# Stacked graph-network layers over a 5120-node adjacency matrix

A Trainium2 kernel in raw Bass, and a series of changes to it. Each change is traced through the code, then its result is given.

The kernel makes seven sweeps over a 10 by 10 grid of 512 by 512 adjacency blocks, and `plan` fixes the order of all block steps, slot loads and squares when the kernel is built. The sync queue loads blocks into eight reused slots and keeps the ten diagonal blocks; TensorE multiplies each block with feature tiles into `acc` for this sweep and `acc_next` for the next, and projects each finished chunk into `nat`. ScalarE squares blocks and copies the blocks of sweep 0 that TensorE turns by transposes, VectorE forms row sums, copies, saves partial sums and finishes the layer arithmetic, and GpSimd computes the reciprocal square roots. Counting semaphores such as `steps_done`, `acc_copied`, `projected`, `x_ready` and `partial_saved` order the engines, and each slot's reload waits for the last step of its earlier buffer.

## The inputs

The reference program's inputs, by name, type and shape:

~~~text
x: float32 [5120, 64]
adj: float32 [5120, 5120]
L0_gnn_W_u: float32 [64, 64]
L0_gnn_diag_u: float32 [2048]
L0_gnn_par_u: float32 [2]
L0_gnn_W_i: float32 [64, 64]
L0_gnn_diag_i: float32 [3072]
L0_gnn_par_i: float32 [2]
L0_gnn_ln_gamma: float32 [64]
L0_gnn_ln_beta: float32 [64]
L1_gnn_W0: float32 [64, 64]
L1_gnn_b0: float32 [64]
L1_gnn_W1: float32 [64, 64]
L1_gnn_b1: float32 [64]
L1_gnn_W2: float32 [64, 64]
L1_gnn_b2: float32 [64]
L2_gnn_t: float32 [1]
L3_gnn_W: float32 [64, 128]
~~~

## The kernel

This version passes the check below.

~~~python
import concourse.bass as bass
from concourse import mybir
from contextlib import ExitStack
N = 5120
D = 64
P = 128
C = 512
NC = N // C
TC = C // P
NT = N // P
USERS = 2048
EPS = 1e-5
SLOTS = 8
BLOCK = TC * C
THIS, NEXT, BOTH, TURN = 0, 1, 2, 3
SWEEPS = 7
UP, DOWN = list(range(NC)), list(range(NC))[::-1]
ORDER = {0: UP, 1: UP, 2: DOWN, 3: UP, 4: DOWN, 5: UP, 6: [0, 9, 1, 8, 2, 7, 3, 6, 5, 4]}
MATRIX = {0: "A", 1: "A", 2: "W", 3: "W", 4: "W", 5: "A", 6: "A", 7: None}
LAG = {1: 2, 2: 3, 3: 3, 4: 2, 5: 3, 6: 0}
LAG_SQUARE = 2
SETTLED = 4
EARLY = (6, 7, 8, 9)
EARLY_LOADS = {(1, 6): 9, (2, 1): 8, (2, 5): 7, (3, 1): 6}
KEPT_LOADS = {(0, 3): 0, (0, 4): 1, (0, 6): 2, (1, 1): 3, (1, 4): 4, (2, 3): 5, (3, 3): 6, (4, 3): 7, (5, 3): 8, (6, 3): 9}
W_USER, W_ITEM, W_L1_0, W_L1_1, W_L1_2, W_SELF, W_NEIGH, W_EYE = range(8)
PROJECT = {0: W_EYE, 1: W_EYE, 2: W_L1_0, 3: W_L1_1, 4: W_L1_2, 5: W_EYE, 6: W_NEIGH}
V_GAMMA, V_BETA, V_B0, V_B1, V_B2 = range(5)
OPERAND = {0: 0, 1: 2, 2: 0, 3: 1, 4: 2, 5: 1, 6: 0, 7: 2}
RESIDUAL = {1: 1, 4: 0, 5: 1, 6: 0}
X_BUF = 1
def blocks_of(s):
    order = ORDER[s]
    for k, i in enumerate(order):
        done, ahead = order[:k], order[k + 1:]
        if s == 0:
            js = list(range(NC))
        elif s == 1:
            js = [i] + ahead[::-1] + done
        elif s < SWEEPS - 1:
            js = [i] + done
        else:
            js = list(range(i, NC))
        yield k, i, js, done if 0 < s < SWEEPS - 1 else []
def plan():
    steps, bufs, issue, turns = [], [], [], []
    def add(s, k, i, j, part, source, buf=None, turn=None, squared=False):
        steps.append(dict(sweep=s, I=i, J=j, part=part, n=s * NC + k, source=source, buf=buf, turn=turn,
                          squared=squared))
        q = len(steps) - 1
        if buf is not None:
            bufs[buf]["last"] = q
            bufs[buf].setdefault("use", q)
            of = bufs[buf].get("of")
            if of is not None:
                bufs[of]["last"] = max(bufs[of].get("last", 0), q)
    def load(s, i, j):
        bufs.append(dict(kind="load", s=s, I=i, J=j))
        issue.append(("slot", len(bufs) - 1))
        return len(bufs) - 1
    early = {}
    for k, i, js, _ in blocks_of(0):
        turned = [i] + ([0] if i in EARLY else [])
        natural = [j for j in js if j not in turned]
        waiting = []
        for at, j in enumerate(natural):
            buf = load(0, i, j)
            if (k, at) in KEPT_LOADS:
                issue.append(("kept", KEPT_LOADS[k, at]))
            if (k, at) in EARLY_LOADS:
                col = EARLY_LOADS[k, at]
                early[col] = load(1, 0, col)
            add(0, k, i, j, THIS, "slot", buf)
            if at in (1, 4) and turned:
                j = turned.pop(0)
                turns.append(dict(I=j, J=i, buf=None if j == i else early[i]))
                turn = len(turns) - 1
                turns[turn]["step"] = len(steps)
                add(0, k, i, j, TURN, "kept" if j == i else "slot", turns[turn]["buf"], turn)
                waiting.append((at + 2, j, turn))
            if waiting and waiting[0][0] == at:
                _, j, turn = waiting.pop(0)
                add(0, k, i, j, THIS, "turned", turn=turn)
    for s in range(1, SWEEPS):
        this_w, next_w = MATRIX[s] == "W", MATRIX[s + 1] == "W"
        lag, at = [], 0
        def due():
            while lag and at >= lag[0][0]:
                lag.pop(0)[1]()
        for k, i, js, shared in blocks_of(s):
            for j in js:
                kept = i == j
                if s == 1 and i == 0 and j in early:
                    own = early[j]
                else:
                    own = None if kept else load(s, i, j)
                here = "kept" if kept else "slot"
                both = j in shared and this_w == next_w and k >= SETTLED
                next_first = j in shared and this_w and not next_w and k >= SETTLED
                if both:
                    add(s, k, i, j, BOTH, here, own, squared=this_w)
                elif next_first:
                    add(s, k, i, j, NEXT, here, own)
                    lag.append((at + LAG_SQUARE, lambda k=k, i=i, j=j, own=own: add(s, k, i, j, THIS, "slot", own, squared=True)))
                else:
                    this = own
                    if this_w and not (own is not None and next_w):
                        bufs.append(dict(kind="square", of=own, I=i))
                        this = len(bufs) - 1
                    if k >= SETTLED and this_w and not next_w:
                        lag.append((at + LAG_SQUARE, lambda k=k, i=i, j=j, this=this: add(s, k, i, j, THIS, "slot", this, squared=True)))
                    else:
                        add(s, k, i, j, THIS, "slot" if this is not None else here, this, squared=this_w)
                    if j in shared:
                        lag.append((at + LAG[s], lambda k=k, i=i, j=j, own=own: add(s, k, i, j, NEXT, "slot", own, squared=next_w)))
                due()
                at += 1
        at += NC * NC
        due()
    ends = {}
    for q, st in enumerate(steps):
        if st["part"] != TURN:
            for part in ((THIS, NEXT) if st["part"] == BOTH else (st["part"],)):
                ends.setdefault((st["n"], part), [q, q])[1] = q
    held = [None] * SLOTS
    loads = [0] * SLOTS
    for k, b in enumerate(bufs):
        slot = min(range(SLOTS), key=lambda q: -1 if held[q] is None else bufs[held[q]]["last"])
        b["slot"], b["before"] = slot, held[slot]
        assert b["before"] is None or bufs[b["before"]]["last"] < b["use"]
        held[slot] = k
        loads[slot] += b["kind"] == "load"
        b["loads"] = loads[slot]
    return steps, bufs, issue, turns, ends
def layers_kernel(nc, out, Anat, At, x, weights, vecs, diag, par, eye):
    f32 = mybir.dt.float32
    ALU = mybir.AluOpType
    ACT = mybir.ActivationFunctionType
    AX = mybir.AxisListType
    steps, bufs, issue, turns, ends = plan()
    n_chunks = SWEEPS * NC
    squares, square_of = [], {}
    for k, st in enumerate(steps):
        buf = st["buf"]
        if st["squared"] and buf not in square_of:
            square_of[buf] = len(squares)
            if bufs[buf]["kind"] == "square":
                squares.append((bufs[buf]["of"], st["I"], buf, None))
            else:
                before = [q for q in range(k) if steps[q]["buf"] == buf]
                squares.append((buf, None, buf, before[-1] if before else None))
    def row_chunk(n):
        return ORDER[n // NC][n % NC]
    def result_of(s, i):
        return s * NC + ORDER[s].index(i)
    def needs(st):
        if st["part"] == TURN:
            return -1
        s = st["sweep"] - (st["part"] == THIS)
        return result_of(s, st["J"]) if s >= 0 else -1
    project_after = {}
    for n in range(n_chunks):
        k = ends[n, THIS][1]
        if k + 1 < len(steps) and needs(steps[k + 1]) != n:
            k += 1
        project_after.setdefault(k, []).append(n)
    this_end = {ends[n, THIS][1]: n for n in range(n_chunks)}
    next_end = {q[1]: n for (n, part), q in ends.items() if part == NEXT}
    next_number = {n: m for m, (_, n) in enumerate(sorted(next_end.items()))}
    save_after = {max(k, ends[n, THIS][1]): n for k, n in next_end.items()}
    both_chunk = {st["n"] for st in steps if st["part"] == BOTH}
    rowsum_number = {k: q for q, k in enumerate(k for k, st in enumerate(steps) if st["sweep"] == 0 and st["source"] == "slot" and st["part"] == THIS)}
    rowsum_of_buf = {steps[k]["buf"]: q for k, q in rowsum_number.items()}
    turned_use = {st["turn"]: k for k, st in enumerate(steps) if st["source"] == "turned"}
    def halves(s):
        t, x = OPERAND[s], OPERAND[s + 1]
        low, high = slice(0, D), slice(D, P)
        assert abs(t - x) == 1
        return (t, low, high) if t < x else (x, high, low)
    ctx = ExitStack()
    with ctx:
        def sb(name, shape):
            return ctx.enter_context(nc.sbuf_tensor(name, shape, f32))
        def ps(name, shape):
            return ctx.enter_context(nc.psum_tensor(name, shape, f32))
        def sem(name):
            return ctx.enter_context(nc.semaphore(name))
        slot_sb = [sb(f"slot{q}", [P, TC, C]) for q in range(SLOTS)]
        diag_sb = [sb(f"diagonal{i}", [P, TC, C]) for i in range(NC)]
        feats = sb("features", [P, NT, 3, D])
        feat = [feats[:, :, q, :] for q in range(3)]
        partial = sb("partial", [P, NC, C])
        acc_sb = [sb(f"acc_sb{q}", [P, C]) for q in range(2)]
        w_sb = sb("weights_sb", [P, 8, D])
        v_sb = sb("vectors_sb", [P, 5, D])
        dg_sb = sb("row_scale", [P, NT])
        par_sb = sb("par_sb", [P, 4])
        pp_sb = sb("par_product", [P, 2])
        eye_sb = sb("eye_sb", [P, P])
        spare = sb("rowsums_then_x3T", [P, C])
        rowsum = spare[:, 0:NC * NT].rearrange("p (c t) -> p c t", c=NC)
        rdeg = sb("rdeg", [P, NT])
        h0 = sb("work0", [P, TC, D])
        h1 = sb("work1", [P, TC, D])
        h2 = sb("work2", [P, TC, D])
        s4 = sb("row_sum", [P, TC])
        v4 = sb("row_square_sum", [P, TC])
        r4 = sb("row_rstd", [P, TC])
        minus_half = sb("minus_half", [P, TC])
        xT_sb = partial[0:D, :, :].rearrange("p c n -> p (c n)")
        turned_sb = [partial[:, q * TC:(q + 1) * TC, :] for q in range(2)]
        x3T = spare[0:D, :]
        acc = [ps(f"acc{q}", [P, C]) for q in range(2)]
        acc_next = [ps(f"acc_next{q}", [P, C]) for q in range(2)]
        nat = [ps(f"nat{q}", [P, 2, TC, D]) for q in range(2)]
        tr = [ps(f"transposed{q}", [P, C]) for q in range(2)]
        turn_banks = [acc_next[0], acc_next[1], tr[0], tr[1]]
        slot_loaded = [sem(f"slot{q}_loaded") for q in range(SLOTS)]
        diag_loaded = [sem(f"diagonal{i}_loaded") for i in range(NC)]
        inputs_loaded = sem("inputs_loaded")
        x_loaded = sem("x_loaded")
        x_transposed = sem("x_transposed")
        xT_copied = sem("xT_copied")
        steps_done = sem("steps_done")
        squares_done = sem("squares_done")
        rowsums_done = sem("rowsums_done")
        dense_done = sem("dense_done")
        e_ready = sem("e_ready")
        acc_copied = sem("acc_copied")
        partial_saved = sem("partial_saved")
        projected = sem("projected")
        x_ready = sem("x_ready")
        var_ready = sem("var_ready")
        rstd_ready = sem("rstd_ready")
        exponent_ready = sem("exponent_ready")
        turn_row_done = sem("turn_row_done")
        turn_row_copied = sem("turn_row_copied")
        x3_transposed = sem("x3_transposed")
        x3T_copied = sem("x3T_copied")
        dve_step = sem("dve_step")
        out_stored = sem("out_stored")
        N_INPUTS = 6
        def bcast4(ap):
            return ap.unsqueeze(2).to_broadcast([P, TC, D])
        def vec4(v):
            return v_sb[:, v, :].unsqueeze(1).to_broadcast([P, TC, D])
        dense_banks = [acc[0][:], acc[1][:], nat[0][:].rearrange("p a t d -> p (a t d)"),
                       nat[1][:].rearrange("p a t d -> p (a t d)"), acc_next[0][:]]
        block = ctx.enter_context(nc.Block())
        @block.sync
        def _(sp):
            sp.dma_start(feat[X_BUF], x).then_inc(x_loaded, 16)
            sp.dma_start(eye_sb[:], eye).then_inc(inputs_loaded, 16)
            sp.dma_start(w_sb[0:D], weights).then_inc(inputs_loaded, 16)
            sp.dma_start(w_sb[D:P], weights).then_inc(inputs_loaded, 16)
            sp.dma_start(v_sb[:], vecs).then_inc(inputs_loaded, 16)
            sp.dma_start(dg_sb[:], diag).then_inc(inputs_loaded, 16)
            sp.dma_start(par_sb[:], par).then_inc(inputs_loaded, 16)
            for what, k in issue:
                if what == "kept":
                    sp.dma_start(diag_sb[k][:], At[k, k]).then_inc(diag_loaded[k], 16)
                    continue
                b = bufs[k]
                if b["before"] is not None:
                    sp.wait_ge(steps_done, bufs[b["before"]]["last"] + 1)
                    if b["before"] in rowsum_of_buf:
                        sp.wait_ge(rowsums_done, rowsum_of_buf[b["before"]] + 1)
                source = Anat if b["s"] == 0 else At
                sp.dma_start(slot_sb[b["slot"]][:], source[b["I"], b["J"]]).then_inc(slot_loaded[b["slot"]], 16)
        @block.scalar
        def _(act):
            for g in range(NT // 8):
                for h in range(2):
                    act.wait_ge(x_transposed, 2 * g + h + 1)
                    nc.scalar.copy(xT_sb[:, (2 * g + h) * C:(2 * g + h + 1) * C], turn_banks[(2 * g + h) % 4][0:D, :]).then_inc(xT_copied, 1)
            for t in range(len(turns)):
                if t >= 2:
                    act.wait_ge(steps_done, turned_use[t - 2] + 1)
                for r in range(TC):
                    if r < TC - 1:
                        act.wait_ge(turn_row_done, t * (TC - 1) + r + 1)
                    else:
                        act.wait_ge(steps_done, turns[t]["step"] + 1)
                    at = turns[t]["J"], turns[t]["I"] * TC + r
                    nc.scalar.activation(turned_sb[t % 2][:, r, :], turn_banks[r][:], ACT.Copy,
                                         accum_out=rowsum[:, at[0], at[1]:at[1] + 1]).then_inc(turn_row_copied, 1)
            for src, diag_i, dst, before in squares:
                if src is None:
                    act.wait_ge(diag_loaded[diag_i], 16)
                    source = diag_sb[diag_i]
                else:
                    act.wait_ge(slot_loaded[bufs[src]["slot"]], 16 * bufs[src]["loads"])
                    source = slot_sb[bufs[src]["slot"]]
                if before is not None:
                    act.wait_ge(steps_done, before + 1)
                if dst != src:
                    act.wait_ge(steps_done, bufs[bufs[dst]["before"]]["last"] + 1)
                nc.scalar.activation(slot_sb[bufs[dst]["slot"]][:], source[:], ACT.Square).then_inc(squares_done, 1)
            for c, i in enumerate(ORDER[SWEEPS - 1]):
                act.wait_ge(x_ready, (SWEEPS - 1) * NC + c + 1)
                act.dma_start(out[:, i * TC:(i + 1) * TC, :], feat[OPERAND[SWEEPS]][:, i * TC:(i + 1) * TC, :]).then_inc(out_stored, 16)
            act.wait_ge(out_stored, 16 * NC)
        @block.gpsimd
        def _(pool):
            nc.gpsimd.memset(minus_half[:], -0.5).then_inc(exponent_ready, 1)
            pool.wait_ge(exponent_ready, 1)
            for k in range(5 * NC):
                pool.wait_ge(var_ready, k + 1)
                nc.gpsimd.tensor_tensor(r4[:], v4[:], minus_half[:], ALU.pow).then_inc(rstd_ready, 1)
        @block.tensor
        def _(pe):
            pe.wait_ge(inputs_loaded, 16 * N_INPUTS)
            pe.wait_ge(x_loaded, 16)
            for c in range(NC):
                if c >= 4:
                    pe.wait_ge(xT_copied, c - 3)
                for q in range(TC):
                    last = nc.tensor.transpose(turn_banks[c % 4][0:D, q * P:(q + 1) * P], feat[X_BUF][:, c * TC + q, :], eye_sb[:])
                last.then_inc(x_transposed, 1)
            for g in range(NT // 8):
                pe.wait_ge(xT_copied, 2 * g + 2)
                for q in range(8):
                    t = 8 * g + q
                    w = W_USER if t < USERS // P else W_ITEM
                    last = nc.tensor.matmul(dense_banks[g][:, q * D:(q + 1) * D], xT_sb[:, t * P:(t + 1) * P],
                                            w_sb[0:D, w, :], start=True, stop=True)
                last.then_inc(dense_done, 1)
            pe.wait_ge(e_ready, NT // 8)
            known = 0
            for k, st in enumerate(steps):
                s, n, part = st["sweep"], st["n"], st["part"]
                first = [p for p in (THIS, NEXT) if ends.get((n, p), (None,))[0] == k]
                if needs(st) + 1 > known:
                    known = needs(st) + 1
                    pe.wait_ge(x_ready, known)
                if st["source"] == "kept":
                    pe.wait_ge(diag_loaded[st["J"]], 16)
                    a = diag_sb[st["J"]]
                elif st["source"] == "turned":
                    pe.wait_ge(turn_row_copied, (st["turn"] + 1) * TC)
                    a = turned_sb[st["turn"] % 2]
                else:
                    b = bufs[st["buf"]]
                    a = slot_sb[b["slot"]]
                    if st["squared"]:
                        pe.wait_ge(squares_done, square_of[st["buf"]] + 1)
                    else:
                        pe.wait_ge(slot_loaded[b["slot"]], 16 * b["loads"])
                if part == TURN:
                    for r in range(TC):
                        if st["turn"] > 0:
                            pe.wait_ge(turn_row_copied, (st["turn"] - 1) * TC + r + 1)
                        for q in range(TC):
                            last = nc.tensor.transpose(turn_banks[r][:, q * P:(q + 1) * P], a[:, q, r * P:(r + 1) * P], eye_sb[:])
                        if r < TC - 1:
                            last.then_inc(turn_row_done, 1)
                if THIS in first and n >= 2:
                    pe.wait_ge(acc_copied, n - 1)
                if NEXT in first:
                    m = next_number[n]
                    if m >= 2:
                        pe.wait_ge(partial_saved, m - 1)
                if part == BOTH:
                    low, _, _ = halves(s)
                    bank = acc_next[next_number[n] % 2]
                    for q in range(TC):
                        last = nc.tensor.matmul(bank[:], feats[:, st["J"] * TC + q, low:low + 2, :].rearrange("p b d -> p (b d)"), a[:, q, :],
                                                start=NEXT in first and q == 0, stop=q == TC - 1 and next_end.get(k) == n)
                elif part in (THIS, NEXT):
                    bank = acc[n % 2] if part == THIS else acc_next[next_number[n] % 2]
                    x_op = feat[OPERAND[s + part]]
                    ends_here = (this_end if part == THIS else next_end).get(k) == n
                    if part == THIS and n in both_chunk:
                        ends_here = True
                    for q in range(TC):
                        half = slice(D * (q % 2), D * (q % 2) + D)
                        last = nc.tensor.matmul(bank[half, :], x_op[:, st["J"] * TC + q, :], a[:, q, :],
                                                start=part in first and q < 2, stop=ends_here and q >= 2)
                last.then_inc(steps_done, 1)
                if s == SWEEPS - 1 and THIS in first:
                    if n > (SWEEPS - 1) * NC:
                        pe.wait_ge(x3T_copied, n - (SWEEPS - 1) * NC)
                    for q in range(TC):
                        last = nc.tensor.transpose(tr[0][0:D, q * P:(q + 1) * P], feat[OPERAND[s]][:, st["I"] * TC + q, :], eye_sb[:])
                    last.then_inc(x3_transposed, 1)
                for m in project_after.get(k, []):
                    ms = m // NC
                    pe.wait_ge(acc_copied, m + 1)
                    if m >= 2:
                        pe.wait_ge(x_ready, m - 1)
                    for q in range(TC):
                        last = nc.tensor.matmul(nat[m % 2][:, 0, q, :], acc_sb[m % 2][:, q * P:(q + 1) * P],
                                                w_sb[:, PROJECT[ms], :], start=True, stop=True)
                    if ms == SWEEPS - 1:
                        mc = m - (SWEEPS - 1) * NC
                        pe.wait_ge(x3T_copied, mc + 1)
                        for q in range(TC):
                            last = nc.tensor.matmul(nat[m % 2][:, 1, q, :], x3T[:, q * P:(q + 1) * P],
                                                    w_sb[0:D, W_SELF, :], start=True, stop=True)
                    last.then_inc(projected, 1)
        @block.vector
        def _(dve):
            chain = [0]
            norms = [0]
            def link(ins):
                chain[0] += 1
                ins.then_inc(dve_step, 1)
                dve.wait_ge(dve_step, chain[0])
            V = nc.vector
            def centre(src):
                link(V.tensor_reduce(s4[:], src, AX.X, ALU.add))
                link(V.scalar_tensor_tensor(h1[:], bcast4(s4[:]), -1.0 / D, src, ALU.mult, ALU.add))
                link(V.tensor_tensor(h2[:], h1[:], h1[:], ALU.mult))
                norms[0] += 1
                link(V.tensor_reduce(s4[:], h2[:], AX.X, ALU.add))
                V.tensor_scalar(v4[:], s4[:], D * EPS, None, ALU.add).then_inc(var_ready, 1)
                dve.wait_ge(rstd_ready, norms[0])
            def normed(dst):
                return V.scalar_tensor_tensor(dst, h1[:], float(D) ** 0.5, bcast4(r4[:]), ALU.mult, ALU.mult)
            def finish(n):
                s = n // NC
                i = row_chunk(n)
                rows = slice(i * TC, (i + 1) * TC)
                src = nat[n % 2][:, 0]
                dst = feat[OPERAND[s + 1]][:, rows, :]
                dve.wait_ge(projected, n + 1)
                if s == 0:
                    last = V.tensor_copy(dst, src)
                elif s == 1:
                    centre(src)
                    link(normed(h0[:]))
                    link(V.tensor_tensor(h0[:], h0[:], vec4(V_GAMMA), ALU.mult))
                    link(V.tensor_tensor(h0[:], h0[:], vec4(V_BETA), ALU.add))
                    link(V.scalar_tensor_tensor(h0[:], feat[RESIDUAL[s]][:, rows, :], 2.0, h0[:], ALU.mult, ALU.add))
                    centre(h0[:])
                    last = normed(dst)
                elif s in (2, 3):
                    last = V.tensor_tensor(dst, src, vec4(V_B0 + s - 2), ALU.add)
                elif s == 4:
                    link(V.tensor_tensor(h0[:], src, vec4(V_B2), ALU.add))
                    link(V.tensor_tensor(h0[:], h0[:], feat[RESIDUAL[s]][:, rows, :], ALU.add))
                    centre(h0[:])
                    last = normed(dst)
                elif s == 5:
                    x2 = feat[RESIDUAL[s]][:, rows, :]
                    link(V.tensor_tensor(h0[:], src, x2, ALU.mult))
                    link(V.tensor_reduce(s4[:], h0[:], AX.X, ALU.add))
                    link(V.tensor_scalar(h2[:], x2, 0.9, 1.0, ALU.mult, ALU.add))
                    link(V.scalar_tensor_tensor(h0[:], bcast4(s4[:]), -0.01, h2[:], ALU.mult, ALU.add))
                    centre(h0[:])
                    last = normed(dst)
                else:
                    link(V.tensor_tensor(h0[:], src, bcast4(rdeg[:, rows]), ALU.mult))
                    link(V.tensor_tensor(h0[:], h0[:], nat[n % 2][:, 1], ALU.add))
                    link(V.tensor_tensor(h0[:], h0[:], feat[RESIDUAL[s]][:, rows, :], ALU.add))
                    centre(h0[:])
                    last = normed(dst)
                last.then_inc(x_ready, 1)
                dve.wait_ge(x_ready, n + 1)
            dve.wait_ge(inputs_loaded, 16 * N_INPUTS)
            link(V.tensor_tensor(pp_sb[:], par_sb[:, 0:4:2], par_sb[:, 1:4:2], ALU.mult))
            UT = USERS // P
            link(V.tensor_scalar(dg_sb[:, 0:UT], dg_sb[:, 0:UT], pp_sb[:, 0:1], None, ALU.mult))
            link(V.tensor_scalar(dg_sb[:, UT:NT], dg_sb[:, UT:NT], pp_sb[:, 1:2], None, ALU.mult))
            for g in range(NT // 8):
                rows = slice(8 * g, 8 * g + 8)
                bank = dense_banks[g].rearrange("p (t d) -> p t d", d=D)
                dve.wait_ge(dense_done, g + 1)
                link(V.tensor_tensor(bank, bank, dg_sb[:, rows].unsqueeze(2).to_broadcast([P, 8, D]), ALU.mult))
                V.tensor_tensor(feat[OPERAND[0]][:, rows, :], bank, feat[X_BUF][:, rows, :], ALU.add).then_inc(e_ready, 1)
            dve.wait_ge(e_ready, NT // 8)
            for k, st in enumerate(steps):
                s, n = st["sweep"], st["n"]
                if k in rowsum_number:
                    b = bufs[st["buf"]]
                    dve.wait_ge(slot_loaded[b["slot"]], 16 * b["loads"])
                    V.tensor_reduce(rowsum[:, st["I"], st["J"] * TC:(st["J"] + 1) * TC], slot_sb[b["slot"]][:], AX.X, ALU.add).then_inc(rowsums_done, 1)
                if this_end.get(k) == n:
                    dve.wait_ge(steps_done, k + 1)
                    if n >= 2:
                        dve.wait_ge(projected, n - 1)
                    copy = acc_sb[n % 2]
                    earlier = result_of(s - 1, row_chunk(n)) if s > 0 else None
                    if earlier in next_number:
                        dve.wait_ge(partial_saved, next_number[earlier] + 1)
                        ins = V.tensor_tensor(copy[:], acc[n % 2][:], partial[:, row_chunk(n), :], ALU.add)
                    else:
                        ins = V.tensor_copy(copy[:], acc[n % 2][:])
                    if n in both_chunk:
                        link(ins)
                        mine = halves(s)[1]
                        ins = V.tensor_tensor(copy[mine, :], copy[mine, :], acc_next[next_number[n] % 2][mine, :], ALU.add)
                    ins.then_inc(acc_copied, 1)
                    dve.wait_ge(acc_copied, n + 1)
                if k in save_after:
                    m_of = save_after[k]
                    m = next_number[m_of]
                    dve.wait_ge(steps_done, k + 1)
                    i = row_chunk(m_of)
                    if m_of in both_chunk:
                        _, mine, others = halves(s)
                        link(V.memset(partial[mine, i, :], 0.0))
                        ins = V.tensor_copy(partial[others, i, :], acc_next[m % 2][others, :])
                    else:
                        ins = V.tensor_copy(partial[:, i, :], acc_next[m % 2][:])
                    ins.then_inc(partial_saved, 1)
                if s == SWEEPS - 1 and ends[n, THIS][0] == k:
                    c = n - (SWEEPS - 1) * NC
                    dve.wait_ge(x3_transposed, c + 1)
                    dve.wait_ge(projected, n)
                    V.tensor_copy(x3T, tr[0][0:D, :]).then_inc(x3T_copied, 1)
                for m in project_after.get(k, []):
                    finish(m)
                if k == ends[NC, THIS][1]:
                    dve.wait_ge(rowsums_done, len(rowsum_number))
                    dve.wait_ge(turn_row_copied, len(turns) * TC)
                    link(V.tensor_reduce(rdeg[:], rowsum.rearrange("p c t -> p t c"), AX.X, ALU.add))
                    link(V.tensor_scalar(rdeg[:], rdeg[:], 1.0, None, ALU.add))
                    link(V.reciprocal(rdeg[:], rdeg[:]))
def kernel(**inputs):
    import numpy as np
    import concourse.bacc as bacc
    from concourse.bass_utils import run_bass_kernel_spmd
    a = {k: np.asarray(v) for k, v in inputs.items()}
    A = a["adj"]
    def blocks(m):
        return np.ascontiguousarray(m.reshape(NC, TC, P, NC, C).transpose(3, 0, 2, 1, 4))
    def tiled(v):
        return np.ascontiguousarray(np.moveaxis(v.reshape(NT, P, *v.shape[1:]), 0, 1))
    L3 = a["L3_gnn_W"]
    weights = np.ascontiguousarray(np.stack([
        a["L0_gnn_W_u"], a["L0_gnn_W_i"], a["L1_gnn_W0"].T, a["L1_gnn_W1"].T, a["L1_gnn_W2"].T,
        L3[:, :D].T, L3[:, D:].T, np.eye(D, dtype=np.float32)], axis=1))
    vecs = np.ascontiguousarray(np.broadcast_to(np.stack([
        a["L0_gnn_ln_gamma"], a["L0_gnn_ln_beta"], a["L1_gnn_b0"], a["L1_gnn_b1"], a["L1_gnn_b2"]]), (P, 5, D)))
    par = np.ascontiguousarray(np.broadcast_to(np.concatenate([a["L0_gnn_par_u"], a["L0_gnn_par_i"]]), (P, 4)))
    arrays = {
        "A_natural": blocks(A), "A_transposed": blocks(A.T),
        "x": tiled(a["x"]), "weights": weights, "vecs": vecs,
        "diag": tiled(np.concatenate([a["L0_gnn_diag_u"], a["L0_gnn_diag_i"]])), "par": par,
        "eye": np.eye(P, dtype=np.float32),
    }
    nc = bacc.Bacc("TRN2", target_bir_lowering=False, num_devices=1)
    args = [nc.dram_tensor(f"in_{k}", v.shape, mybir.dt.float32, kind="ExternalInput").ap() for k, v in arrays.items()]
    out = nc.dram_tensor("out", (P, NT, D), mybir.dt.float32, kind="ExternalOutput").ap()
    layers_kernel(nc, out, *args)
    r = run_bass_kernel_spmd(nc, [{f"in_{k}": v for k, v in arrays.items()}], core_ids=[0])
    got = r.results[0]["out"]
    return np.ascontiguousarray(np.moveaxis(got, 0, 1)).reshape(N, D)
~~~

## The check

Each version is built for the chip and then run in the instruction-level simulator with its race detector on. The run must end, and the outputs must be finite and agree with the reference within bounds. A version can fail by a data race (a PSUM bank conflict among them), a semaphore race, a deadlock, NaN or inf, wrong values, a read of memory that it has not written, or a refusal by the build. The simulator fills memory that was never written with NaN and refuses most reads of bytes that still belong to an earlier tile.

## Change 1, to the kernel above

~~~diff
--- before.py
+++ after.py
@@ -472,9 +472,14 @@
             for k, st in enumerate(steps):
                 s, n = st["sweep"], st["n"]
                 if k in rowsum_number:
-                    b = bufs[st["buf"]]
-                    dve.wait_ge(slot_loaded[b["slot"]], 16 * b["loads"])
-                    V.tensor_reduce(rowsum[:, st["I"], st["J"] * TC:(st["J"] + 1) * TC], slot_sb[b["slot"]][:], AX.X, ALU.add).then_inc(rowsums_done, 1)
+                    if st["source"] == "turned":
+                        dve.wait_ge(turn_row_copied, (st["turn"] + 1) * TC)
+                        a = turned_sb[st["turn"] % 2]
+                    else:
+                        b = bufs[st["buf"]]
+                        dve.wait_ge(slot_loaded[b["slot"]], 16 * b["loads"])
+                        a = slot_sb[b["slot"]][:]
+                    V.tensor_reduce(rowsum[:, st["I"], st["J"] * TC:(st["J"] + 1) * TC], a, AX.X, ALU.add).then_inc(rowsums_done, 1)
                 if this_end.get(k) == n:
                     dve.wait_ge(steps_done, k + 1)
                     if n >= 2:
@@ -512,8 +517,7 @@
                 for m in project_after.get(k, []):
                     finish(m)
                 if k == ends[NC, THIS][1]:
-                    dve.wait_ge(rowsums_done, len(rowsum_number))
-                    dve.wait_ge(turn_row_copied, len(turns) * TC)
+                    dve.wait_ge(rowsums_done, NC * NC)
                     link(V.tensor_reduce(rdeg[:], rowsum.rearrange("p c t -> p t c"), AX.X, ALU.add))
                     link(V.tensor_scalar(rdeg[:], rdeg[:], 1.0, None, ALU.add))
                     link(V.reciprocal(rdeg[:], rdeg[:]))
~~~

VectorE's row-sum branch in the step loop gains a case for turned blocks, and the wait before `rdeg` becomes `rowsums_done` at `NC * NC` in place of `len(rowsum_number)` and `turn_row_copied`. Two things are to be checked: whether the increments that `rowsum_number` gives `rowsums_done` reach `NC * NC`, and whether every `accum_out` write to `rowsum` is ordered before the reduction into `rdeg`.

`rowsum_number` still requires `st["source"] == "slot" and st["part"] == THIS`. Of the 100 `THIS` steps of sweep 0, ten diagonal blocks and the four of `EARLY` are turned, so 86 steps are numbered and the turned case is never entered. Each numbered step gives one `.then_inc(rowsums_done, 1)`; the count ends at 86, and the wait asks for `NC * NC`, 100.

The `accum_out` writes are ordered even so. TensorE's turned steps wait for `turn_row_copied`, up to 56, and VectorE waits on `steps_done` at the end of each chunk that holds them.

The wait for 100 stands in VectorE's own stream at `ends[NC, THIS][1]`, past the last increment. Chunk 10 is copied, so `acc_copied` is 11; `finish(10)` is not reached, and GpSimd waits for its first `var_ready`. TensorE runs chunk 11 and one step of chunk 12, 114 + 10 + 10 + 1 = 135 steps, then its projection of chunk 11 waits for `acc_copied` 12, owed by VectorE. `steps_done` stays at 135, and slot reloads and the squares behind them stop too.

Verdict: it deadlocks.

Result: the version deadlocked.

~~~text
DeadlockException: Deadlock detected!
simulate(): machine quiescent with 20 timeline(s) still parked — deadlock:
  core 0 I-1099: parked on SemWait { wait: SyncWait { sync_type: semaphore, id: 103, ant_name: Some("slot3_loaded"), wait_mode: sem_ge_imm, wait_value: Some(112), wait_reg: None }, receive_overhead_ns: 4 }
  core 0 I-1661: parked on SemWait { wait: SyncWait { sync_type: semaphore, id: 131, ant_name: Some("var_ready"), wait_mode: sem_ge_imm, wait_value: Some(1), wait_reg: None }, receive_overhead_ns: 35 }
  core 0 I-1663: parked on DeviceAcquire { device: Engine { engine: Pool, component: WAIT_STAGE }, role: OTHER, parts: DeviceParts { mask: 65535, mode: 0 } }
  core 0 I-1665: parked on DeviceAcquire { device: Engine { engine: Pool, component: WAIT_STAGE }, role: OTHER, parts: DeviceParts { mask: 65535, mode: 0 } }
[cut]
~~~

## Change 2, to the kernel above

This one passes the check and is taken as given; some later changes start from it.

~~~diff
--- before.py
+++ after.py
@@ -281,9 +281,9 @@
                         act.wait_ge(turn_row_done, t * (TC - 1) + r + 1)
                     else:
                         act.wait_ge(steps_done, turns[t]["step"] + 1)
-                    at = turns[t]["J"], turns[t]["I"] * TC + r
+                    tile = turns[t]["I"] * TC + r
                     nc.scalar.activation(turned_sb[t % 2][:, r, :], turn_banks[r][:], ACT.Copy,
-                                         accum_out=rowsum[:, at[0], at[1]:at[1] + 1]).then_inc(turn_row_copied, 1)
+                                         accum_out=rowsum[:, turns[t]["J"], tile:tile + 1]).then_inc(turn_row_copied, 1)
             for src, diag_i, dst, before in squares:
                 if src is None:
                     act.wait_ge(diag_loaded[diag_i], 16)
~~~

## Change 3, to the kernel above

~~~diff
--- before.py
+++ after.py
@@ -14,8 +14,7 @@
 BLOCK = TC * C
 THIS, NEXT, BOTH, TURN = 0, 1, 2, 3
 SWEEPS = 7
-UP, DOWN = list(range(NC)), list(range(NC))[::-1]
-ORDER = {0: UP, 1: UP, 2: DOWN, 3: UP, 4: DOWN, 5: UP, 6: [0, 9, 1, 8, 2, 7, 3, 6, 5, 4]}
+ASC = {0: True, 1: True, 2: False, 3: True, 4: False, 5: True, 6: True}
 MATRIX = {0: "A", 1: "A", 2: "W", 3: "W", 4: "W", 5: "A", 6: "A", 7: None}
 LAG = {1: 2, 2: 3, 3: 3, 4: 2, 5: 3, 6: 0}
 LAG_SQUARE = 2
@@ -30,7 +29,7 @@
 RESIDUAL = {1: 1, 4: 0, 5: 1, 6: 0}
 X_BUF = 1
 def blocks_of(s):
-    order = ORDER[s]
+    order = list(range(NC)) if ASC[s] else list(range(NC))[::-1]
     for k, i in enumerate(order):
         done, ahead = order[:k], order[k + 1:]
         if s == 0:
@@ -40,7 +39,7 @@
         elif s < SWEEPS - 1:
             js = [i] + done
         else:
-            js = list(range(i, NC))
+            js = [i] + ahead
         yield k, i, js, done if 0 < s < SWEEPS - 1 else []
 def plan():
     steps, bufs, issue, turns = [], [], [], []
@@ -150,9 +149,9 @@
                 before = [q for q in range(k) if steps[q]["buf"] == buf]
                 squares.append((buf, None, buf, before[-1] if before else None))
     def row_chunk(n):
-        return ORDER[n // NC][n % NC]
+        return n % NC if ASC[n // NC] else NC - 1 - n % NC
     def result_of(s, i):
-        return s * NC + ORDER[s].index(i)
+        return s * NC + (i if ASC[s] else NC - 1 - i)
     def needs(st):
         if st["part"] == TURN:
             return -1
@@ -169,9 +168,9 @@
     next_number = {n: m for m, (_, n) in enumerate(sorted(next_end.items()))}
     save_after = {max(k, ends[n, THIS][1]): n for k, n in next_end.items()}
     both_chunk = {st["n"] for st in steps if st["part"] == BOTH}
-    rowsum_number = {k: q for q, k in enumerate(k for k, st in enumerate(steps) if st["sweep"] == 0 and st["source"] == "slot" and st["part"] == THIS)}
-    rowsum_of_buf = {steps[k]["buf"]: q for k, q in rowsum_number.items()}
-    turned_use = {st["turn"]: k for k, st in enumerate(steps) if st["source"] == "turned"}
+    rowsum_number = {k: q for q, k in enumerate(k for k, st in enumerate(steps) if st["sweep"] == 0 and st["part"] == THIS)}
+    rowsum_of_buf = {steps[k]["buf"]: q for k, q in rowsum_number.items() if steps[k]["source"] == "slot"}
+    turned_use = {steps[k]["turn"]: (k, q) for k, q in rowsum_number.items() if steps[k]["source"] == "turned"}
     def halves(s):
         t, x = OPERAND[s], OPERAND[s + 1]
         low, high = slice(0, D), slice(D, P)
@@ -275,7 +274,8 @@
                     nc.scalar.copy(xT_sb[:, (2 * g + h) * C:(2 * g + h + 1) * C], turn_banks[(2 * g + h) % 4][0:D, :]).then_inc(xT_copied, 1)
             for t in range(len(turns)):
                 if t >= 2:
-                    act.wait_ge(steps_done, turned_use[t - 2] + 1)
+                    act.wait_ge(steps_done, turned_use[t - 2][0] + 1)
+                    act.wait_ge(rowsums_done, turned_use[t - 2][1] + 1)
                 for r in range(TC):
                     if r < TC - 1:
                         act.wait_ge(turn_row_done, t * (TC - 1) + r + 1)
@@ -296,8 +296,8 @@
                 if dst != src:
                     act.wait_ge(steps_done, bufs[bufs[dst]["before"]]["last"] + 1)
                 nc.scalar.activation(slot_sb[bufs[dst]["slot"]][:], source[:], ACT.Square).then_inc(squares_done, 1)
-            for c, i in enumerate(ORDER[SWEEPS - 1]):
-                act.wait_ge(x_ready, (SWEEPS - 1) * NC + c + 1)
+            for i in range(NC):
+                act.wait_ge(x_ready, (SWEEPS - 1) * NC + i + 1)
                 act.dma_start(out[:, i * TC:(i + 1) * TC, :], feat[OPERAND[SWEEPS]][:, i * TC:(i + 1) * TC, :]).then_inc(out_stored, 16)
             act.wait_ge(out_stored, 16 * NC)
         @block.gpsimd
@@ -472,9 +472,14 @@
             for k, st in enumerate(steps):
                 s, n = st["sweep"], st["n"]
                 if k in rowsum_number:
-                    b = bufs[st["buf"]]
-                    dve.wait_ge(slot_loaded[b["slot"]], 16 * b["loads"])
-                    V.tensor_reduce(rowsum[:, st["I"], st["J"] * TC:(st["J"] + 1) * TC], slot_sb[b["slot"]][:], AX.X, ALU.add).then_inc(rowsums_done, 1)
+                    if st["source"] == "turned":
+                        dve.wait_ge(turn_row_copied, (st["turn"] + 1) * TC)
+                        a = turned_sb[st["turn"] % 2]
+                    else:
+                        b = bufs[st["buf"]]
+                        dve.wait_ge(slot_loaded[b["slot"]], 16 * b["loads"])
+                        a = slot_sb[b["slot"]][:]
+                    V.tensor_reduce(rowsum[:, st["I"], st["J"] * TC:(st["J"] + 1) * TC], a, AX.X, ALU.add).then_inc(rowsums_done, 1)
                 if this_end.get(k) == n:
                     dve.wait_ge(steps_done, k + 1)
                     if n >= 2:
@@ -512,8 +517,7 @@
                 for m in project_after.get(k, []):
                     finish(m)
                 if k == ends[NC, THIS][1]:
-                    dve.wait_ge(rowsums_done, len(rowsum_number))
-                    dve.wait_ge(turn_row_copied, len(turns) * TC)
+                    dve.wait_ge(rowsums_done, NC * NC)
                     link(V.tensor_reduce(rdeg[:], rowsum.rearrange("p c t -> p t c"), AX.X, ALU.add))
                     link(V.tensor_scalar(rdeg[:], rdeg[:], 1.0, None, ALU.add))
                     link(V.reciprocal(rdeg[:], rdeg[:]))
~~~

`ORDER` gives way to `ASC`, so the last sweep runs upward, and VectorE also sums each turned block into `rowsum`, with ScalarE's `accum_out` kept. Two things are to be checked: whether both writers of a turned block's `rowsum` columns, and the reuse of `turned_sb`, are ordered by semaphores, and whether the `projected` and `x3T_copied` waits can all be met when the last sweep ends in a one-step chunk.

ScalarE's `accum_out` writes a turned block's four `rowsum` columns and raises `turn_row_copied` per row. VectorE waits for `(st["turn"] + 1) * TC` before its reduction writes the same sums there, so the second writer follows the first. All 100 `THIS` steps of sweep 0 are now numbered, so `rowsums_done` reaches `NC * NC`. `turned_sb[t % 2]` has two readers, and ScalarE waits for both through `turned_use[t - 2]`: `steps_done` for TensorE, `rowsums_done` for VectorE. Both counts belong to a step earlier than turn t, so no circle forms.

Upward, sweep 6 ends with n = 68 in two steps and n = 69 in one, and `project_after` puts both projections on that last step. There TensorE needs `x3T_copied` 9, transposes for 69, and projects 68 with `acc_copied` 69; both counts were given at earlier steps, and `projected` becomes 69. VectorE, having raised `acc_copied` to 70, waits for exactly that 69 before it overwrites `x3T`. Its copy makes `x3T_copied` 10, which releases projection 69, and the two `finish` calls get 69 and 70.

Verdict: it passes the check.

Result: the version passed the check.

## Change 4, on top of change 3

~~~diff
--- before.py
+++ after.py
@@ -281,9 +281,7 @@
                         act.wait_ge(turn_row_done, t * (TC - 1) + r + 1)
                     else:
                         act.wait_ge(steps_done, turns[t]["step"] + 1)
-                    at = turns[t]["J"], turns[t]["I"] * TC + r
-                    nc.scalar.activation(turned_sb[t % 2][:, r, :], turn_banks[r][:], ACT.Copy,
-                                         accum_out=rowsum[:, at[0], at[1]:at[1] + 1]).then_inc(turn_row_copied, 1)
+                    nc.scalar.copy(turned_sb[t % 2][:, r, :], turn_banks[r][:]).then_inc(turn_row_copied, 1)
             for src, diag_i, dst, before in squares:
                 if src is None:
                     act.wait_ge(diag_loaded[diag_i], 16)
~~~

ScalarE's copy of each turned row into `turned_sb` becomes a plain `nc.scalar.copy` without `accum_out`. Two things are to be checked: whether every `rowsum` column of a turned block is still written by some instruction before `rdeg` is reduced from it, and whether `turn_row_copied` still rises once per row, after the row is in `turned_sb`, for TensorE and VectorE.

In the version it starts from, `rowsum_number` numbers all 100 `THIS` steps of sweep 0. For the 14 turned ones VectorE reduces `turned_sb[st["turn"] % 2]` into `rowsum[:, st["I"], st["J"] * TC:(st["J"] + 1) * TC]`. A turn's `J` is its step's `I` and its `I` the step's `J`, so these are the four columns that `accum_out` filled. One hundred reductions of four columns cover all `NC * NT` = 400, and `rdeg` waits for `rowsums_done` at `NC * NC`, so no column is left unwritten.

`nc.scalar.copy` writes the same `turned_sb[t % 2][:, r, :]` and carries the same `.then_inc(turn_row_copied, 1)`. The Trainium skill's page on PSUM states that such an increment fires on the instruction's completion and that ScalarE's queue is strict FIFO. A count of `(st["turn"] + 1) * TC` therefore means that all four rows are in place, and TensorE's turned matmuls and VectorE's reduction both wait for it. TensorE's wait for `(st["turn"] - 1) * TC + r + 1` likewise still shows that bank r was read before it is overwritten.

Verdict: it passes the check.

Result: the version passed the check.

## Change 5, on top of change 2

~~~diff
--- before.py
+++ after.py
@@ -17,14 +17,15 @@
 UP, DOWN = list(range(NC)), list(range(NC))[::-1]
 ORDER = {0: UP, 1: UP, 2: DOWN, 3: UP, 4: DOWN, 5: UP, 6: [0, 9, 1, 8, 2, 7, 3, 6, 5, 4]}
 MATRIX = {0: "A", 1: "A", 2: "W", 3: "W", 4: "W", 5: "A", 6: "A", 7: None}
-LAG = {1: 2, 2: 3, 3: 3, 4: 2, 5: 3, 6: 0}
+LAG = {1: 2, 2: 4, 3: 4, 4: 2, 5: 4, 6: 0}
 LAG_SQUARE = 2
-SETTLED = 4
-EARLY = (6, 7, 8, 9)
-EARLY_LOADS = {(1, 6): 9, (2, 1): 8, (2, 5): 7, (3, 1): 6}
+SETTLED = 3
+SETTLED_END = NC - 1
+EARLY = (5, 6, 7, 8, 9)
+EARLY_LOADS = {(4, 3): 5, (5, 3): 6, (6, 5): 7, (7, 5): 8, (8, 5): 9}
 KEPT_LOADS = {(0, 3): 0, (0, 4): 1, (0, 6): 2, (1, 1): 3, (1, 4): 4, (2, 3): 5, (3, 3): 6, (4, 3): 7, (5, 3): 8, (6, 3): 9}
-W_USER, W_ITEM, W_L1_0, W_L1_1, W_L1_2, W_SELF, W_NEIGH, W_EYE = range(8)
-PROJECT = {0: W_EYE, 1: W_EYE, 2: W_L1_0, 3: W_L1_1, 4: W_L1_2, 5: W_EYE, 6: W_NEIGH}
+W_USER, W_ITEM, W_L1_0, W_L1_1, W_L1_2, W_SELF, W_NEIGH = range(7)
+PROJECT = {2: W_L1_0, 3: W_L1_1, 4: W_L1_2, 6: W_NEIGH}
 V_GAMMA, V_BETA, V_B0, V_B1, V_B2 = range(5)
 OPERAND = {0: 0, 1: 2, 2: 0, 3: 1, 4: 2, 5: 1, 6: 0, 7: 2}
 RESIDUAL = {1: 1, 4: 0, 5: 1, 6: 0}
@@ -95,8 +96,8 @@
                 else:
                     own = None if kept else load(s, i, j)
                 here = "kept" if kept else "slot"
-                both = j in shared and this_w == next_w and k >= SETTLED
-                next_first = j in shared and this_w and not next_w and k >= SETTLED
+                both = j in shared and this_w == next_w and SETTLED <= k < SETTLED_END
+                next_first = j in shared and this_w and not next_w and SETTLED <= k < SETTLED_END
                 if both:
                     add(s, k, i, j, BOTH, here, own, squared=this_w)
                 elif next_first:
@@ -191,7 +192,7 @@
         feat = [feats[:, :, q, :] for q in range(3)]
         partial = sb("partial", [P, NC, C])
         acc_sb = [sb(f"acc_sb{q}", [P, C]) for q in range(2)]
-        w_sb = sb("weights_sb", [P, 8, D])
+        w_sb = sb("weights_sb", [P, 7, D])
         v_sb = sb("vectors_sb", [P, 5, D])
         dg_sb = sb("row_scale", [P, NT])
         par_sb = sb("par_sb", [P, 4])
@@ -213,6 +214,7 @@
         acc = [ps(f"acc{q}", [P, C]) for q in range(2)]
         acc_next = [ps(f"acc_next{q}", [P, C]) for q in range(2)]
         nat = [ps(f"nat{q}", [P, 2, TC, D]) for q in range(2)]
+        nat_halves = [b[:].rearrange("p a t d -> p (a t d)").rearrange("p (t e) -> p t e", t=TC) for b in nat]
         tr = [ps(f"transposed{q}", [P, C]) for q in range(2)]
         turn_banks = [acc_next[0], acc_next[1], tr[0], tr[1]]
         slot_loaded = [sem(f"slot{q}_loaded") for q in range(SLOTS)]
@@ -389,8 +391,11 @@
                     if m >= 2:
                         pe.wait_ge(x_ready, m - 1)
                     for q in range(TC):
-                        last = nc.tensor.matmul(nat[m % 2][:, 0, q, :], acc_sb[m % 2][:, q * P:(q + 1) * P],
-                                                w_sb[:, PROJECT[ms], :], start=True, stop=True)
+                        rows_q = acc_sb[m % 2][:, q * P:(q + 1) * P]
+                        if ms in PROJECT:
+                            last = nc.tensor.matmul(nat[m % 2][:, 0, q, :], rows_q, w_sb[:, PROJECT[ms], :], start=True, stop=True)
+                        else:
+                            last = nc.tensor.transpose(nat_halves[m % 2][:, q, :], rows_q, eye_sb[:])
                     if ms == SWEEPS - 1:
                         mc = m - (SWEEPS - 1) * NC
                         pe.wait_ge(x3T_copied, mc + 1)
@@ -424,10 +429,13 @@
                 src = nat[n % 2][:, 0]
                 dst = feat[OPERAND[s + 1]][:, rows, :]
                 dve.wait_ge(projected, n + 1)
+                if s not in PROJECT:
+                    both = nat_halves[n % 2].rearrange("p t (h d) -> p t d h", h=2)
                 if s == 0:
-                    last = V.tensor_copy(dst, src)
+                    last = V.tensor_reduce(dst, both, AX.X, ALU.add)
                 elif s == 1:
-                    centre(src)
+                    link(V.tensor_reduce(h0[:], both, AX.X, ALU.add))
+                    centre(h0[:])
                     link(normed(h0[:]))
                     link(V.tensor_tensor(h0[:], h0[:], vec4(V_GAMMA), ALU.mult))
                     link(V.tensor_tensor(h0[:], h0[:], vec4(V_BETA), ALU.add))
@@ -443,7 +451,8 @@
                     last = normed(dst)
                 elif s == 5:
                     x2 = feat[RESIDUAL[s]][:, rows, :]
-                    link(V.tensor_tensor(h0[:], src, x2, ALU.mult))
+                    link(V.tensor_reduce(h0[:], both, AX.X, ALU.add))
+                    link(V.tensor_tensor(h0[:], h0[:], x2, ALU.mult))
                     link(V.tensor_reduce(s4[:], h0[:], AX.X, ALU.add))
                     link(V.tensor_scalar(h2[:], x2, 0.9, 1.0, ALU.mult, ALU.add))
                     link(V.scalar_tensor_tensor(h0[:], bcast4(s4[:]), -0.01, h2[:], ALU.mult, ALU.add))
@@ -530,7 +539,7 @@
     L3 = a["L3_gnn_W"]
     weights = np.ascontiguousarray(np.stack([
         a["L0_gnn_W_u"], a["L0_gnn_W_i"], a["L1_gnn_W0"].T, a["L1_gnn_W1"].T, a["L1_gnn_W2"].T,
-        L3[:, :D].T, L3[:, D:].T, np.eye(D, dtype=np.float32)], axis=1))
+        L3[:, :D].T, L3[:, D:].T], axis=1))
     vecs = np.ascontiguousarray(np.broadcast_to(np.stack([
         a["L0_gnn_ln_gamma"], a["L0_gnn_ln_beta"], a["L1_gnn_b0"], a["L1_gnn_b1"], a["L1_gnn_b2"]]), (P, 5, D)))
     par = np.ascontiguousarray(np.broadcast_to(np.concatenate([a["L0_gnn_par_u"], a["L0_gnn_par_i"]]), (P, 4)))
~~~

Identity projections become transposes into `nat_halves` with the halves summed on VectorE, and the early loads, lags and settled range of `plan` are retuned. Two things are to be checked: whether each transpose stays in its own part of a `nat` bank and the reduction adds matching halves, and whether `plan` gives realizable slot orders where `SETTLED_END` bounds `both` and `next_first` but not the lagged `THIS`.

`nat_halves` views a bank's 512 fp32 columns as `TC` groups of 128, so transpose q writes columns 128q to 128q + 127 and the four fill 2 KiB without overlap. Row 64h + d of `acc_sb` becomes column 64h + d of its group, and `"p t (h d) -> p t d h"` puts h innermost, so `AX.X` adds columns d and 64 + d, the sum that the stacked identity gave. TensorE reuses a bank after `x_ready` at `m - 1`, raised behind the reduction.

In sweep 4's last chunk, positions 45 to 54, the diagonal gets a square buffer and every other position p a load and a square; `THIS`, then `NEXT`, follow at p + 2, since `LAG_SQUARE` and `LAG[4]` are both 2. The eight slots hold the loads of 37 to 44, ended at 39 to 46. By smallest `last`, the diagonal's square replaces 37's load, 49's square replaces the diagonal's (47 against 51), and 50's pair replaces 46's (48 against 52). Every replaced buffer ends at least four positions before the need. In sweep 0 the five early loads leave three slots for blocks used one at a time. In sweeps 2, 3 and 5, lag 4 puts the third chunk's last `NEXT` one step after the fourth chunk's last `BOTH`; `next_number` sorts by these ends, so the two take different `acc_next` banks and `partial_saved` rises in that order.

Verdict: it passes the check.

Result: the version passed the check.

## Change 6, on top of change 2

~~~diff
--- before.py
+++ after.py
@@ -281,9 +281,7 @@
                         act.wait_ge(turn_row_done, t * (TC - 1) + r + 1)
                     else:
                         act.wait_ge(steps_done, turns[t]["step"] + 1)
-                    tile = turns[t]["I"] * TC + r
-                    nc.scalar.activation(turned_sb[t % 2][:, r, :], turn_banks[r][:], ACT.Copy,
-                                         accum_out=rowsum[:, turns[t]["J"], tile:tile + 1]).then_inc(turn_row_copied, 1)
+                    nc.scalar.copy(turned_sb[t % 2][:, r, :], turn_banks[r][:]).then_inc(turn_row_copied, 1)
             for src, diag_i, dst, before in squares:
                 if src is None:
                     act.wait_ge(diag_loaded[diag_i], 16)
@@ -296,8 +294,8 @@
                 if dst != src:
                     act.wait_ge(steps_done, bufs[bufs[dst]["before"]]["last"] + 1)
                 nc.scalar.activation(slot_sb[bufs[dst]["slot"]][:], source[:], ACT.Square).then_inc(squares_done, 1)
-            for c, i in enumerate(ORDER[SWEEPS - 1]):
-                act.wait_ge(x_ready, (SWEEPS - 1) * NC + c + 1)
+            for i in range(NC):
+                act.wait_ge(x_ready, (SWEEPS - 1) * NC + i + 1)
                 act.dma_start(out[:, i * TC:(i + 1) * TC, :], feat[OPERAND[SWEEPS]][:, i * TC:(i + 1) * TC, :]).then_inc(out_stored, 16)
             act.wait_ge(out_stored, 16 * NC)
         @block.gpsimd
~~~

ScalarE copies turned rows without `accum_out`, and the final stores run over `range(NC)` in place of `ORDER[SWEEPS - 1]`. Two things are to be checked: whether every column of `rowsum` that the `rdeg` reduction reads has been written, and whether the `x_ready` count awaited before each store to `out` covers the row chunk `i` that the store reads.

The reduction into `rdeg` reads all of `rowsum`, `NC * NT` = 400 columns of `spare`. VectorE writes columns for the steps in `rowsum_number`, which the version it starts from limits to source "slot": 86 blocks, 344 columns. The other 14 blocks, ten diagonals and the four of `EARLY`, are turned, and their 56 columns were filled by `accum_out=rowsum[:, turns[t]["J"], tile:tile + 1]`. `nc.scalar.copy` writes `turned_sb` alone. At `ends[NC, THIS][1]` the waits for 86 and 56 are both met, and `V.tensor_reduce(rdeg[:], ...)` reads columns such as `rowsum[:, 0, 0:4]`, block (0, 0), that were never written. On a chip the degrees would take stale bytes in place of these sums.

The stores hold a second fault. `ORDER[6]` begins 0, 9, 1, so n = 61 finishes row chunk 9 and n = 62 finishes row chunk 1. The store of i = 1 waits for `x_ready` 62, while row chunk 1 is complete at 63. That store belongs to sweep 6 and the reduction into `rdeg` to sweep 1, so the unwritten columns are met first.

Verdict: it reads memory that it has not written, or goes out of bounds.

Result: the version read memory that it had not written, or went out of bounds.

~~~text
RuntimeError: Attempt to read data for sbuf tensor rowsums_then_x3T (id: 34) accessed memory that's partially uninitialized
~~~

## Change 7, on top of change 5

~~~diff
--- before.py
+++ after.py
@@ -18,7 +18,7 @@
 ORDER = {0: UP, 1: UP, 2: DOWN, 3: UP, 4: DOWN, 5: UP, 6: [0, 9, 1, 8, 2, 7, 3, 6, 5, 4]}
 MATRIX = {0: "A", 1: "A", 2: "W", 3: "W", 4: "W", 5: "A", 6: "A", 7: None}
 LAG = {1: 2, 2: 4, 3: 4, 4: 2, 5: 4, 6: 0}
-LAG_SQUARE = 2
+LAG_SQUARE = 3
 SETTLED = 3
 SETTLED_END = NC - 1
 EARLY = (5, 6, 7, 8, 9)
@@ -108,7 +108,7 @@
                     if this_w and not (own is not None and next_w):
                         bufs.append(dict(kind="square", of=own, I=i))
                         this = len(bufs) - 1
-                    if k >= SETTLED and this_w and not next_w:
+                    if SETTLED <= k < SETTLED_END and this_w and not next_w:
                         lag.append((at + LAG_SQUARE, lambda k=k, i=i, j=j, this=this: add(s, k, i, j, THIS, "slot", this, squared=True)))
                     else:
                         add(s, k, i, j, THIS, "slot" if this is not None else here, this, squared=this_w)
@@ -246,12 +246,18 @@
             return ap.unsqueeze(2).to_broadcast([P, TC, D])
         def vec4(v):
             return v_sb[:, v, :].unsqueeze(1).to_broadcast([P, TC, D])
+        x_parts = [(diag_sb[NC - 2][:].rearrange("p t (q d) -> p (t q) d", d=D), slice(0, BLOCK // D)),
+                   (diag_sb[NC - 1][:].rearrange("p t (q d) -> p (t q) d", d=D)[:, 0:NT - BLOCK // D, :], slice(BLOCK // D, NT))]
+        def x_tiles(first, end):
+            part, rows = x_parts[first >= BLOCK // D]
+            return part[:, first - rows.start:end - rows.start, :]
         dense_banks = [acc[0][:], acc[1][:], nat[0][:].rearrange("p a t d -> p (a t d)"),
                        nat[1][:].rearrange("p a t d -> p (a t d)"), acc_next[0][:]]
         block = ctx.enter_context(nc.Block())
         @block.sync
         def _(sp):
-            sp.dma_start(feat[X_BUF], x).then_inc(x_loaded, 16)
+            for part, rows in x_parts:
+                sp.dma_start(part, x[:, rows, :]).then_inc(x_loaded, 16)
             sp.dma_start(eye_sb[:], eye).then_inc(inputs_loaded, 16)
             sp.dma_start(w_sb[0:D], weights).then_inc(inputs_loaded, 16)
             sp.dma_start(w_sb[D:P], weights).then_inc(inputs_loaded, 16)
@@ -260,6 +266,8 @@
             sp.dma_start(par_sb[:], par).then_inc(inputs_loaded, 16)
             for what, k in issue:
                 if what == "kept":
+                    if k >= NC - 2:
+                        sp.wait_ge(e_ready, NT // 8)
                     sp.dma_start(diag_sb[k][:], At[k, k]).then_inc(diag_loaded[k], 16)
                     continue
                 b = bufs[k]
@@ -312,12 +320,12 @@
         @block.tensor
         def _(pe):
             pe.wait_ge(inputs_loaded, 16 * N_INPUTS)
-            pe.wait_ge(x_loaded, 16)
+            pe.wait_ge(x_loaded, 32)
             for c in range(NC):
                 if c >= 4:
                     pe.wait_ge(xT_copied, c - 3)
                 for q in range(TC):
-                    last = nc.tensor.transpose(turn_banks[c % 4][0:D, q * P:(q + 1) * P], feat[X_BUF][:, c * TC + q, :], eye_sb[:])
+                    last = nc.tensor.transpose(turn_banks[c % 4][0:D, q * P:(q + 1) * P], x_tiles(c * TC + q, c * TC + q + 1)[:, 0, :], eye_sb[:])
                 last.then_inc(x_transposed, 1)
             for g in range(NT // 8):
                 pe.wait_ge(xT_copied, 2 * g + 2)
@@ -466,6 +474,9 @@
                     last = normed(dst)
                 last.then_inc(x_ready, 1)
                 dve.wait_ge(x_ready, n + 1)
+            dve.wait_ge(x_loaded, 32)
+            for part, rows in x_parts:
+                link(V.tensor_copy(feat[X_BUF][:, rows, :], part))
             dve.wait_ge(inputs_loaded, 16 * N_INPUTS)
             link(V.tensor_tensor(pp_sb[:], par_sb[:, 0:4:2], par_sb[:, 1:4:2], ALU.mult))
             UT = USERS // P
@@ -476,7 +487,7 @@
                 bank = dense_banks[g].rearrange("p (t d) -> p t d", d=D)
                 dve.wait_ge(dense_done, g + 1)
                 link(V.tensor_tensor(bank, bank, dg_sb[:, rows].unsqueeze(2).to_broadcast([P, 8, D]), ALU.mult))
-                V.tensor_tensor(feat[OPERAND[0]][:, rows, :], bank, feat[X_BUF][:, rows, :], ALU.add).then_inc(e_ready, 1)
+                V.tensor_tensor(feat[OPERAND[0]][:, rows, :], bank, x_tiles(rows.start, rows.stop), ALU.add).then_inc(e_ready, 1)
             dve.wait_ge(e_ready, NT // 8)
             for k, st in enumerate(steps):
                 s, n = st["sweep"], st["n"]
~~~

`x` is loaded into `diag_sb[NC - 2]` and `diag_sb[NC - 1]` and copied to `feat[X_BUF]`, `LAG_SQUARE` becomes 3, and `SETTLED_END` bounds the lagged `THIS`. Two things are to be checked: whether the `e_ready` wait puts the last two kept loads after every read of `x` there, and whether the longer lag leaves each slot's last use ahead of the load that replaces it.

`x_loaded` reaches 32 when both DMAs have landed, tiles 0 to 31 in `diag_sb[8]` and 32 to 39 in `diag_sb[9]`. The readers there are TensorE's transposes, VectorE's two linked `tensor_copy` and its five adds; no `x_tiles` range crosses tile 32. The fifth `e_ready` sits on the last add, behind the copies in VectorE's stream. That add waited for `dense_done` 5, raised by matmuls that TensorE issues after all forty transposes. `sp.wait_ge(e_ready, NT // 8)` thus places kept loads 8 and 9 after every read, and the stage it waits for needs neither load.

In sweep 4 a lagged `THIS` now comes at p + 3. When the last chunk, positions 45 to 54, begins, the slots hold the loads of 37 to 44, ended at 40 to 47. There `THIS` runs at p from a square and `NEXT` at p + 2. The diagonal's square replaces 37's load, ended at 40. The pair of 48 replaces the diagonal's square and 42's load, both ended at 45; the pair of 54 takes slots ended at 51. The margin never falls below three positions. Chunk 48's last three `THIS` steps fall among chunk 49's, but the two chunks accumulate in `acc[0]` and `acc[1]`.

Verdict: it passes the check.

Result: the version passed the check.

## Change 8, on top of change 5

~~~diff
--- before.py
+++ after.py
@@ -108,7 +108,7 @@
                     if this_w and not (own is not None and next_w):
                         bufs.append(dict(kind="square", of=own, I=i))
                         this = len(bufs) - 1
-                    if k >= SETTLED and this_w and not next_w:
+                    if SETTLED <= k < SETTLED_END and this_w and not next_w:
                         lag.append((at + LAG_SQUARE, lambda k=k, i=i, j=j, this=this: add(s, k, i, j, THIS, "slot", this, squared=True)))
                     else:
                         add(s, k, i, j, THIS, "slot" if this is not None else here, this, squared=this_w)
@@ -283,9 +283,9 @@
                         act.wait_ge(turn_row_done, t * (TC - 1) + r + 1)
                     else:
                         act.wait_ge(steps_done, turns[t]["step"] + 1)
-                    tile = turns[t]["I"] * TC + r
+                    at = turns[t]["J"], turns[t]["I"] * TC + r
                     nc.scalar.activation(turned_sb[t % 2][:, r, :], turn_banks[r][:], ACT.Copy,
-                                         accum_out=rowsum[:, turns[t]["J"], tile:tile + 1]).then_inc(turn_row_copied, 1)
+                                         accum_out=rowsum[:, at[0], at[1]:at[1] + 1]).then_inc(turn_row_copied, 1)
             for src, diag_i, dst, before in squares:
                 if src is None:
                     act.wait_ge(diag_loaded[diag_i], 16)
~~~

The lagged `THIS` steps are limited to `k < SETTLED_END`, so the last chunk of the fifth sweep adds them at once, and `tile` becomes the tuple `at`. Two things are to be checked: whether that chunk's square buffers and loads get slots whose earlier users finish before the immediate `THIS` steps, and whether `accum_out` still names the same column of `rowsum`.

When the last chunk of sweep 4 begins at position 45, the eight slots hold the loads of positions 37 to 44, whose lagged `THIS` steps end at 39 to 46. The diagonal's square replaces 37's load and is used at 45. Each later position p adds a load and a square, with `THIS` at p and `NEXT` at p + 2. By smallest `last`, 46 replaces buffers ended at 40 and 41, 47 those at 42 and 43, 48 those at 44 and 45, 51 those at 48, and 54 those at 51. Every replaced buffer ends three positions or more before the step that needs its slot. Chunk 48's last two `THIS` steps fall among these steps but accumulate in `acc[0]`; chunk 49 opens `acc[1]` after `acc_copied` 48, and chunk 47 ended at 37.

`at` is bound for each `r` just ahead of the activation, as `turns[t]["J"]` and `turns[t]["I"] * TC + r`. The slice `rowsum[:, at[0], at[1]:at[1] + 1]` is therefore the same single column that `tile` named, and all 15 turns still fill their four columns.

Verdict: it passes the check.

Result: the version passed the check.
